# A change to a kernel

A Trainium2 kernel in raw Bass. Each change is traced through the code before it is run; then its result is given, and at the end why.

## The inputs

From the reference program:

~~~python
kernel_name = 'mk_perceiver_d2_seqx_r4_59ca26'
~~~

The reference program's inputs, by name, type and shape:

~~~text
x: float32 [4, 256, 256]
ctx_1024: float32 [4, 4096, 256]
mask_BxSxS2_ik1: int32 [4, 256, 4096]
L0_xattn_Wq: float32 [1024, 256]
L0_xattn_bq: float32 [1024]
L0_xattn_Wk: float32 [1024, 256]
L0_xattn_bk: float32 [1024]
L0_xattn_Wv: float32 [1024, 256]
L0_xattn_bv: float32 [1024]
L0_xattn_Wo: float32 [256, 1024]
L0_xattn_bo: float32 [256]
L0_attn_in_w: float32 [1024, 256]
L0_attn_conv_w: float32 [512, 1, 4]
L0_attn_conv_b: float32 [512]
L0_attn_xproj_w: float32 [48, 512]
L0_attn_dt_w: float32 [512, 16]
L0_attn_dt_b: float32 [512]
L0_attn_A_log: float32 [512, 16]
L0_attn_D: float32 [512]
L0_attn_out_w: float32 [256, 512]
L0_ffn_norm_gamma: float32 [256]
L0_ffn_slot_norm_gamma: float32 [256]
L0_ffn_slot_embeds: float32 [8, 128, 256]
L0_ffn_w1: float32 [8, 256, 1024]
L0_ffn_b1: float32 [8, 1024]
L0_ffn_w2: float32 [8, 1024, 256]
L0_ffn_b2: float32 [8, 256]
L1_xattn_Wq: float32 [256, 256]
L1_xattn_bq: float32 [256]
L1_xattn_Wk: float32 [256, 256]
L1_xattn_bk: float32 [256]
L1_xattn_Wv: float32 [256, 256]
L1_xattn_bv: float32 [256]
L1_xattn_Wo: float32 [256, 256]
L1_xattn_bo: float32 [256]
L1_attn_Wq: float32 [256, 256]
L1_attn_bq: float32 [256]
L1_attn_Wk: float32 [256, 256]
L1_attn_bk: float32 [256]
L1_attn_Wv: float32 [256, 256]
L1_attn_bv: float32 [256]
L1_attn_Wo: float32 [256, 256]
L1_attn_bo: float32 [256]
L1_ffn_w_gate: float32 [768, 256]
L1_ffn_w_up: float32 [768, 256]
L1_ffn_w_down: float32 [256, 768]
~~~

## The kernel

This version passes the check below. Parts that the changes do not touch are left out, as marked.

~~~python
from collections import namedtuple
from contextlib import ExitStack
import concourse.bass as bass
from concourse import mybir
F32 = mybir.dt.float32
F32R = mybir.dt.float32r
BF16 = mybir.dt.bfloat16
I32 = mybir.dt.int32
ALU = mybir.AluOpType
ACT = mybir.ActivationFunctionType
AX = mybir.AxisListType
P = 128
BANK = 512
B = 4
S = 256
D = 256
S2 = 4096
KD = D // P
QT = S // P
NT = B * QT
TOK = B * S
LN_EPS = 1e-5
XN_DH = 16
# ... lines 24 to 29 left out
CH = S2 // BANK
JC = BANK // P
# ... lines 32 to 34 left out
        self.pe, self.act, self.dve, self.pool, self.sp = nc.tensor, nc.scalar, nc.vector, nc.gpsimd, nc.sync
    def sb(self, name, shape, dt=F32, scope=None, side=None):
        return (scope or self.ctx).enter_context(self.nc.sbuf_tensor(name, shape, dt, side=side))
# ... lines 38 to 47 left out
def setup(k):
    k.X = k.sb("x_residual", [P, NT, D])
    k.PS = k.ctx.enter_context(k.nc.psum_tensor("psum", [P, 8, BANK], F32))
# ... lines 51 to 53 left out
    k.zero = k.sb("zero", [P, 1])
    k.ones = k.sb("ones", [P, P])
    k.Y = k.sb("y_normed", [P, NT, D])
    k.YT = k.sb("y_transposed", [P, KD, TOK])
# ... lines 58 to 63 left out
    k.ln = k.sems("ln", "stats aggr root rstd y yt_pe yt_dve yt_act")
    k.sp.dma_start(k.X[:], k.dram["x"].rearrange("b (q p) d -> p (b q) d", p=P)).then_inc(k.io.x_in, 16)
    k.pool.memset(k.ident[:], 0.0)
    k.pool.memset(k.zero[:], 0.0)
    k.pool.memset(k.round[:], FFN_ROUND)
    k.pool.memset(k.ones[:], 1.0)
    k.pool.memset(k.eps[:], LN_EPS).then_inc(k.io.cleared, 1)
    k.pool.wait_ge(k.io.cleared, 1)
    k.pool.affine_select(out=k.ident[:], in_=k.ident[:], compare_op=ALU.not_equal, fill=1.0, base=0,
                         pattern=[[-1, P]], channel_multiplier=1).then_inc(k.io.constants, 1)
    for engine in (k.pe, k.act, k.dve, k.pool):
        engine.wait_ge(k.io.constants, 1)
def first_stats_dve(k):
    k.dve.wait_ge(k.io.x_in, 16)
    for t in range(NT):
        k.dve.bn_stats(k.stats[:, t, :], k.X[:, t, :]).then_inc(k.ln.stats, 1)
def norm_dve(k, l):
    k.dve.wait_ge(k.ln.stats, NT * (l + 1))
    for t in range(NT):
        last = k.dve.bn_aggr(k.mv[:, t, :], k.stats[:, t, :])
    last.then_inc(k.ln.aggr, 1)
    k.dve.wait_ge(k.ln.root, l + 1)
    k.dve.reciprocal(k.rstd[:], k.std[:]).then_inc(k.ln.rstd, 1)
    k.dve.wait_ge(k.ln.rstd, l + 1)
    for t in range(NT):
        k.dve.tensor_scalar(k.Y[:, t, :], k.X[:, t, :], k.mv[:, t, 0:1], k.rstd[:, t:t + 1],
                            ALU.subtract, ALU.mult).then_inc(k.ln.y, 1)
def norm_act(k, l):
    k.act.wait_ge(k.ln.aggr, l + 1)
    k.act.activation(k.std[:], k.mv[:, :, 1], ACT.Sqrt, bias=k.eps[:, 0:1]).then_inc(k.ln.root, 1)
def yt_pe(k, l, n):
    for g in range(NT // 4):
        for c in range(KD):
            for j in range(4):
                if c == 0:
                    k.pe.wait_ge(k.ln.y, NT * l + 4 * g + j + 1)
                last = k.pe.transpose(k.PS[:, KD * g + c, j * P:(j + 1) * P],
                                      k.Y[:, 4 * g + j, c * P:(c + 1) * P], k.ident[:])
            last.then_inc(k.ln.yt_pe, 1)
def yt_dve(k, n):
    for g in range(NT // 4):
        k.dve.wait_ge(k.ln.yt_pe, 4 * n + KD * g + 1)
        k.dve.tensor_copy(k.YT[:, 0, 4 * g * P:4 * (g + 1) * P], k.PS[:, KD * g, :]).then_inc(k.ln.yt_dve, 1)
def yt_act(k, n):
    for g in range(NT // 4):
        k.act.wait_ge(k.ln.yt_pe, 4 * n + KD * g + 2)
        k.act.copy(k.YT[:, 1, 4 * g * P:4 * (g + 1) * P], k.PS[:, KD * g + 1, :]).then_inc(k.ln.yt_act, 1)
def wait_yt(k, engine, n, halves):
    engine.wait_ge(k.ln.yt_dve, 2 * n + halves)
    engine.wait_ge(k.ln.yt_act, 2 * n + halves)
def products(k, out, left, right):
    terms = [(l[i], r[j]) for l, r in zip(left, right) for i, j in ((0, 0), (0, 1), (1, 0))]
    for n, (l, r) in enumerate(terms):
# ... lines 117 to 122 stand in the diff
    def sb(name, shape, dt=F32):
        return k.sb("xw_" + name, shape, dt, scope)
    HK = XW_HK
    t = {n: sb(n, [P, HK]) for n in ("bq", "bk", "bv")}
    t["bvB"], t["bo"] = sb("bv_all_columns", [P, HK, P]), sb("bo", [P, D])
    t["ctxT"] = sb("ctx_transposed_words", [P, CH, 2, KD, BANK], F32R)
    t["ctxN"] = sb("ctx_natural", [P, CH, JC, D])
    raw = [y[:].rearrange("p t d -> p (t d)").rearrange("p (a k s) -> p a k s", a=2, k=KD)[:, a, :, :]
           for y in (k.Y, k.YT) for a in range(2)]
# ... lines 132 to 140 stand in the diff
    t["small"], t["fill"] = sb("small", [P, NT]), sb("fill", [P, NT])
    t["rowC"] = sb("row_constant", [P, D])
    t["qT"], t["q_raw"] = sb("q_folded_words", [P, 2, KD, TOK], F32R), sb("q_folded", [P, KD, BANK])
    t["neg"], t["total"], t["rinv"] = sb("neg_max", [P, NT]), sb("sum", [P, NT]), sb("rsum", [P, NT])
    t["peaks"], t["sums"] = sb("chunk_peaks", [P, 2, CH]), sb("piece_sums", [P, 2, XW_PIECES])
    t["z"], t["zT"] = sb("z", [P, D]), sb("z_transposed", [P, KD, P])
    t["biases"], t["dot"], t["beta"] = sb("bq_times_bk", [P, HK]), sb("bq_dot_bk_partial", [P, 1]), sb("bq_dot_bk", [P, 1])
    return t
def wide_sems(k, clear):
    s = k.sems("xw", "wqk biases bo wvo mask wide bias_dot a_pe a vec_pe vec q_pe q_raw q_hi q_lo small_pe "
                     "small ctx_hi ctx_lo scores filled kept peak neg exp total rinv turned et_act et_dve z_pe z "
                     "zt_pe zt o_pe x m_pe m row_pe row plus stored", clear)
    return s, k.sem_row("xw_ctxT", CH, clear), k.sem_row("xw_ctxN", CH, clear)
def wide_sp(k, t, s, ctxT_in, ctxN_in):
    sp, d = k.sp, k.dram
    def load_words(b, c):
        sp.dma_start(t["raw"](b, c), d["ctxT"][b].rearrange("(k p) s -> p k s", p=P)[
            :, :, c * BANK:(c + 1) * BANK]).then_inc(ctxT_in[c], 16)
    def load_rows(b, c):
        sp.dma_start(t["ctxN"][:, c, :, :], d["ctx_1024"][b, c * BANK:(c + 1) * BANK, :].rearrange(
            "(j p) d -> p j d", p=P)).then_inc(ctxN_in[c], 16)
    def store_words(b, c):
        sp.wait_ge(s.ctx_hi, CH * b + c + 1)
        sp.wait_ge(s.ctx_lo, CH * b + c + 1)
        for a in range(2):
            sp.dma_start(k.ctx_words[b, a].rearrange("(k p) s -> p k s", p=P)[:, :, c * BANK:(c + 1) * BANK],
# ... lines 167 to 177 stand in the diff
        store_words(0, c)
        load_rows(0, c)
    for i in range(NT):
        b = i // QT
        if i % QT == QT - 1 and b + 1 < B:
            for c in range(XW_RAW):
                if b == 0:
                    sp.wait_ge(s.small, 1)
                else:
                    sp.wait_ge(s.ctx_hi, CH * b + c + XW_RAW + 1)
                    sp.wait_ge(s.ctx_lo, CH * b + c + XW_RAW + 1)
                load_words(b + 1, c)
        if i + 1 < NT:
            sp.wait_ge(s.kept, CH * (i + 1))
            load_mask(i + 1)
        if i == 0:
            continue
        j, b = i - 1, (i - 1) // QT
        for c in range(CH):
            if j % QT == QT - 1 and b + 1 < B:
                sp.wait_ge(s.z_pe, CH * j + c + 1)
                load_rows(b + 1, c)
            if j % QT == 0 and b + 1 < B:
                store_words(b + 1, c)
                if c + XW_RAW < CH:
                    load_words(b + 1, c + XW_RAW)
# ... lines 204 to 215 stand in the diff
            pe.wait_ge(s.kept, n - 2)
        if i % QT == 0:
            pe.wait_ge(s.ctx_hi, CH * b + c + 1)
            pe.wait_ge(s.ctx_lo, CH * b + c + 1)
        products(k, PS[:, n % 3, :], [[t["qT"][:, a, kd, i * P:(i + 1) * P] for a in range(2)] for kd in range(KD)],
                 [[t["ctxT"][:, c, a, kd, :] for a in range(2)] for kd in range(KD)]).then_inc(s.scores, 1)
    def turn(i, c):
        half = c // 2 + 4 * i
        if half:
            pe.wait_ge(s.et_dve if c % 2 else s.et_act, half)
        pe.wait_ge(s.exp, XW_PIECES * i + c * XW_PIECES // CH + 1)
        for j in range(JC):
            at = c * BANK + j * P
            last = pe.transpose(PS[:, 3 + c % 2, j * P:(j + 1) * P], t["E"][:, i % 2, at:at + P], k.ident[:])
# ... lines 230 to 244 left out
    def weighted(i):
        b = i // QT
        for c in range(CH):
# ... lines 248 to 250 left out
                z_turned(i - 1)
            if i and c == 3:
                added(i - 1)
            pe.wait_ge(s.et_dve if c % 2 else s.et_act, 4 * i + c // 2 + 1)
            if i % QT == 0:
                pe.wait_ge(ctxN_in[c], 16 * (b + 1))
            if c == 0 and i:
                pe.wait_ge(s.z, i)
            for j in range(JC):
                last = pe.matmul(PS[:, 5, 0:D], t["ET"][:, c % 2, j, :], t["ctxN"][:, c, j, :],
# ... lines 261 to 294 stand in the diff
            scores(i, c)
# ... lines 296 to 303 stand in the diff
            last = pe.matmul(PS[:, 5, 0:D], t["bvB"][:, h, :], t["wo"][:, h, :], start=(h == 0), stop=(h == HK - 1))
        last.then_inc(s.row_pe, 1)
        pe.wait_ge(s.m, 1)
        pe.wait_ge(s.row, 1)
    turn(NT - 1, 0)
    weighted(NT - 1)
    z_turned(NT - 1)
    added(NT - 1)
def wide_act(k, t, s, ctxT_in, ctxN_in):
    act, PS, d = k.act, k.PS, k.dram
    def et_copy(i, c):
# ... lines 315 to 317 left out
        act.copy(t["ET"][:, 0, :, :], PS[:, 3, :].rearrange("p (j q) -> p j q", j=JC)).then_inc(s.et_act, 1)
    def exponentials(i, piece):
        if piece == 0:
# ... lines 321 to 323 left out
        part = t["E"][:, i % 2, piece * S2 // XW_PIECES:(piece + 1) * S2 // XW_PIECES]
        act.activation(part, part, ACT.Exp, bias=t["neg"][:, i:i + 1],
                       accum_out=t["sums"][:, i % 2, piece:piece + 1]).then_inc(s.exp, 1)
    def weighted(i):
        for c in range(CH):
            if c + 1 < CH and c % 2:
                et_copy(i, c + 1)
            if i + 1 < NT and CH - 2 - XW_PIECES <= c < CH - 2:
                exponentials(i + 1, c - (CH - 2 - XW_PIECES))
        act.wait_ge(s.z_pe, CH * (i + 1))
        act.wait_ge(s.rinv, i + 1)
        if i:
            act.wait_ge(s.zt_pe, i)
        act.mul(t["z"][:], PS[:, 5, 0:D], t["rinv"][:, i:i + 1]).then_inc(s.z, 1)
    for n in ("bq", "bk", "bv"):
        act.dma_start(t[n][:], d["L0_xattn_" + n]).then_inc(s.biases, 16)
# ... lines 340 to 361 stand in the diff
        else:
            for piece in range(XW_PIECES):
                exponentials(0, piece)
    et_copy(NT - 1, 0)
    weighted(NT - 1)
def wide_dve(k, t, s, ctxT_in, ctxN_in):
    dve, PS, HK = k.dve, k.PS, XW_HK
    def split_high(b, c):
        dve.wait_ge(ctxT_in[c], 16 * (b + 1))
        if b:
# ... lines 372 to 381 stand in the diff
            dve.wait_ge(s.kept, n + 1)
            dve.tensor_reduce(t["peaks"][:, i % 2, c:c + 1], t["E"][:, i % 2, cols], AX.X, ALU.max).then_inc(s.peak, 1)
    def row_peak(i):
        dve.wait_ge(s.peak, CH * (i + 1))
        dve.tensor_reduce(t["neg"][:, i:i + 1], t["peaks"][:, i % 2, :], AX.X, ALU.max, negate=True).then_inc(s.neg, 1)
    def reciprocal_sum(i):
        dve.wait_ge(s.exp, XW_PIECES * (i + 1))
        dve.tensor_reduce(t["total"][:, i:i + 1], t["sums"][:, i % 2, :], AX.X, ALU.add).then_inc(s.total, 1)
        dve.wait_ge(s.total, i + 1)
# ... lines 391 to 401 left out
    def added(i):
# ... lines 403 to 406 left out
        dve.bn_stats(k.stats[:, i, :], k.X[:, i, :]).then_inc(k.ln.stats, 1)
    def weighted(i):
        b = i // QT
        for c in range(CH):
# ... lines 411 to 414 left out
            if i and c == 3:
                added(i - 1)
            if i + 1 < NT and c == CH - 2 - XW_PIECES:
                row_peak(i + 1)
            if i % QT == 0 and b + 1 < B:
                split_high(b + 1, c)
            if c == 1:
                reciprocal_sum(i)
    first_stats_dve(k)
# ... lines 424 to 462 stand in the diff
        dve.wait_ge(s.bo, 16)
        dve.tensor_tensor(t["rowC"][:], PS[:, 5, 0:D], t["bo"][:], ALU.add).then_inc(s.row, 1)
    weighted(NT - 1)
    z_turned(NT - 1)
    added(NT - 1)
def wide_pool(k, t, s, ctxT_in, ctxN_in):
    def split_low(b, c):
# ... lines 470 to 477 stand in the diff
    for b in range(1, B):
        for c in range(CH):
            split_low(b, c)
def cross_attention_wide(k, clear):
    with ExitStack() as scope:
        t = wide_tiles(k, scope)
        s, ctxT_in, ctxN_in = wide_sems(k, clear)
        for engine in (wide_sp, wide_act, wide_pe, wide_dve, wide_pool):
            engine(k, t, s, ctxT_in, ctxN_in)
# ... lines 487 to 491 left out
def context_scratch(k):
    k.K_words = k.nc.dram_tensor("k_words", (2, B, D, S2), F32, kind="Internal").ap()
    k.ctx_words = k.nc.dram_tensor("ctx_words", (B, 2, D, S2), F32, kind="Internal").ap()
    k.V_all = k.nc.dram_tensor("v_all", (B, CH, P, D // XN_DH // 2, JC * 2 * (XN_DH + 1)), F32, kind="Internal").ap()
def context_tiles(k, scope):
    def sb(name, shape, dt=F32):
        return k.sb("ctx_" + name, shape, dt, scope)
    t = {"bk": sb("bk", [P, KD]), "wk2": sb("wk_words", [P, 2, KD, D], F32R), "wv2": sb("wv_words", [P, 2, KD, D], F32R),
         "minus": sb("minus_identity", [P, P], F32R), "chunk": sb("raw_weights", [P, KD, BANK]),
         "loaded": sb("chunk_words", [P, 2, 2, KD, BANK]), "keys": sb("k_words", [P, 2, 2, BANK], F32R),
         "V": sb("v", [P, D // XN_DH // 2, JC, 2, XN_DH + 1])}
    t["words"] = t["loaded"][:].bitcast(F32R)
    t["wk"], t["wv"] = (t["chunk"][:, i, :].rearrange("p (k n) -> p k n", k=KD) for i in range(2))
# ... lines 505 to 510 left out
class Steps:
    def __init__(self, step):
        self.step, self.at = step, 0
    def upto(self, n):
        while self.at < min(n, CTX_STEPS):
            self.step(self.at)
            self.at += 1
def context_sp(k, t, sems):
    s, kp, kr, ks = sems
    sp, d = k.sp, k.dram
    for name, tile in (("Wk", t["wk"]), ("Wv", t["wv"])):
        sp.dma_start(tile, d[f"L1_xattn_{name}T"].rearrange("(k p) n -> p k n", p=P)).then_inc(s.weights, 16)
    sp.dma_start(t["bk"][:], d["L1_xattn_bk"]).then_inc(s.weights, 16)
    def fetch(i):
        for a in range(2):
            sp.dma_start(t["loaded"][:, i % 2, a, :, :], k.ctx_words[i // CH, a].rearrange("(k p) s -> p k s", p=P)[
                :, :, i % CH * BANK:(i % CH + 1) * BANK]).then_inc((s.in0, s.in1)[i % 2], 16)
    def store_keys(i, m):
        sp.wait_ge(kr[m], 2 * i + 2)
        for word in range(2):
            sp.dma_start(k.K_words[word, i // CH, m * P:(m + 1) * P, i % CH * BANK:(i % CH + 1) * BANK],
# ... lines 532 to 546 left out
def context_pool(k, t, sems):
# ... lines 548 to 551 left out
    for n, (w, w2) in enumerate(((t["wk"], t["wk2"]), (t["wv"], t["wv2"]))):
        pool.tensor_copy(w2[:, 0, :, :], w).then_inc(s.words, 1)
        pool.wait_ge(s.words, 2 * n + 2)
        pool.tensor_tensor(w2[:, 1, :, :], w, w2[:, 0, :, :].bitcast(F32), ALU.subtract).then_inc(s.words, 1)
def context_pe(k, t, sems, bank, free):
    s, kp, kr, ks = sems
    pe, PS = k.pe, k.PS
# ... lines 559 to 569 left out
    def values(i, pair):
        free("values", i, pair)
        for j in range(2):
            at = (2 * pair + j) * P
            last = products(k, PS[:, bank("values", i, pair), j * D:(j + 1) * D],
                            [[t["words"][:, i % 2, a, kd, at:at + P] for a in range(2)] for kd in range(KD)],
# ... lines 576 to 595 left out
def context_act(k, t, sems, bank):
    s, kp, kr, ks = sems
    act = k.act
    def rounded(i, m, n):
# ... lines 600 to 602 left out
        act.activation(t["keys"][:, m, n, :], k.PS[:, bank("keys", i, m), :], ACT.Identity,
                       bias=t["bk"][:, m:m + 1]).then_inc(kr[m], 1)
    def values(i, pair):
# ... lines 606 to 610 left out
        for j in range(2):
            last = act.copy(t["V"][:, :, 2 * pair + j, :, 0:XN_DH],
# ... lines 613 to 658 left out
    half, m, q = mx_unit(new)
# ... lines 660 to 673 left out
def mixer_numbers():
    at = 0
    def context(n):
        nonlocal at
        while at < n:
# ... lines 679 to 682 left out
        half, m, q = mx_unit(new)
# ... lines 684 to 689 left out
    MX_USE.update((use, r) for r, use in enumerate(MX_ORDER))
# ... lines 691 to 702 left out
    def sb(name, shape, dt=F32):
        return k.sb("mx_" + name, shape, dt, scope)
# ... lines 705 to 725 left out
    sp, d = k.sp, k.dram
    sp.dma_start(t["in_w"], d["L0_attn_in_wT"].rearrange("(k p) n -> p k n", p=P)).then_inc(s.in_w, 16)
    sp.wait_ge(s.clear, 3)
    for at in (0, MX_COPY):
# ... lines 730 to 744 left out
        half, m, q = mx_unit(i)
# ... lines 746 to 761 left out
    pe, PS, DT = k.pe, k.PS, MX_DT
# ... lines 763 to 770 left out
        for half in range(2):
# ... lines 772 to 786 left out
        half, m = c // DT, c % DT
# ... lines 788 to 858 left out
def mixer_act(k, t, s, ct, cs):
    act, PS, DT, d = k.act, k.PS, MX_DT, k.dram
    ctx = context_act(k, ct, cs, mx_bank_of)
    norm_act(k, 1)
    act.dma_start(t["A"][:], d["L0_attn_A_log"]).then_inc(s.a_log, 16)
# ... lines 864 to 867 left out
    act.activation(t["A"][:], t["A"][:], ACT.Exp).then_inc(s.aexp, 1)
    act.activation(k.loaded[:, 0:1], k.zero[:], ACT.Silu)
    def gates(m):
        for half in range(2):
# ... lines 872 to 875 left out
        for half in range(2):
# ... lines 877 to 899 left out
    def softplus(c):
        half, m = c // DT, c % DT
        act.wait_ge(s.delta_pe, c + 1)
        act.activation(t["delta"][:, m, half * MX_HALF:(half + 1) * MX_HALF], PS[:, mx_bank_of("step", c), :], ACT.Softplus,
                       bias=t["dt_b"][:, m:m + 1]).then_inc(s.delta, 1)
# ... lines 905 to 909 left out
    def spread(half, q, first):
        for j in range(first, first + MX_NQ):
# ... lines 912 to 915 left out
            act.copy(t["Cb" if of_c else "Bb"][:, n, :], PS[:, mx_bank_of("spread", r), :]).then_inc(s.spread, 1)
    def prepare(i):
        half, m, q = mx_unit(i)
# ... lines 919 to 923 left out
        for j in range(MX_NQ):
            act.activation(t["decay"][i % MX_DECAYS][:, j, :].rearrange("p (b s) -> p b s", b=2)[:, :, 1:], steps,
                           ACT.Exp, scale=t["A"][:, m, q * MX_NQ + j:q * MX_NQ + j + 1]).then_inc(s.dec, 1)
# ... lines 927 to 929 left out
        half, m, q = mx_unit(new)
# ... lines 931 to 945 left out
def mixer_dve(k, t, s, ct, cs):
    dve, PS, DT = k.dve, k.PS, MX_DT
# ... lines 948 to 951 left out
    dve.tensor_scalar(t["A"][:], t["A"][:], -1.0, None, ALU.mult).then_inc(s.a, 1)
# ... lines 953 to 962 left out
    def words(half):
        cols = slice(half * BANK, (half + 1) * BANK)
        dve.wait_ge(s.xproj, half + 1)
        dve.tensor_copy(t["xdbl"][:, cols], PS[:, MX_Y, :]).then_inc(s.xdbl, 1)
        dve.tensor_copy(t["xwords"][:, cols], PS[:, MX_Y, :]).then_inc(s.word_hi, 1)
        dve.wait_ge(s.word_hi, half + 1)
        dve.tensor_tensor(t["xwords"][MX_COPY:, cols], PS[MX_COPY:, MX_Y, :], t["xwords"][MX_COPY:, cols].bitcast(F32),
                          ALU.subtract).then_inc(s.word_lo, 1)
    words(0)
    def changes(c):
        half, m = c // DT, c % DT
# ... lines 974 to 990 left out
        half, m, q = mx_unit(i)
# ... lines 992 to 1001 left out
        half, m, q = mx_unit(i)
# ... lines 1003 to 1026 left out
def mixed_dve(k, s, tile):
# ... lines 1028 to 1030 left out
    k.dve.bn_stats(k.stats[:, tile, :], k.X[:, tile, :]).then_inc(k.ln.stats, 1)
# ... lines 1032 to 1036 left out
        for engine in (mixer_sp, mixer_pool, mixer_act, mixer_pe, mixer_dve):
# ... lines 1038 to 1054 left out
    def sb(name, shape, dt=F32):
        return k.sb("moe_" + name, shape, dt, scope)
# ... lines 1057 to 1077 left out
    sp, d = k.sp, k.dram
# ... lines 1079 to 1111 left out
def moe_pool(k, t, s):
    for e in range(ME_E):
# ... lines 1114 to 1117 left out
        k.pool.tensor_tensor(t["w1"][:, 1, :, :], t["w1_raw"][:], t["w1"][:, 0, :, :].bitcast(F32),
                             ALU.subtract).then_inc(s.w1l, 1)
        k.pool.wait_ge(s.w2h, e + 1)
        k.pool.tensor_tensor(t["w2"][:, 1, :, :], t["w2_raw"][:], t["w2"][:, 0, :, :].bitcast(F32),
                             ALU.subtract).then_inc(s.w2l, 1)
def moe_pe(k, t, s):
    pe, PS = k.pe, k.PS
# ... lines 1125 to 1135 left out
    def tokens_turned():
        pe.wait_ge(k.mx_sems.x, NT)
        for g in range(NT // 4):
            for c in range(KD):
                for j in range(4):
                    if c == 0:
                        pe.wait_ge(k.ln.y, NT * 2 + 4 * g + j + 1)
# ... lines 1143 to 1148 left out
        for half in range(2):
# ... lines 1150 to 1159 left out
    def fill_turned(e):
        pe.wait_ge(s.filled, B * (e + 1))
# ... lines 1162 to 1231 left out
def moe_act(k, t, s):
    act, PS, d = k.act, k.PS, k.dram
    def logits():
        return PS[:, 0:2, :].rearrange("p a n -> p (a n)")
    def split_w1(e):
# ... lines 1237 to 1239 left out
        act.copy(t["w1"][:, 0, :, :], t["w1_raw"][:]).then_inc(s.w1h, 1)
    def split_w2(e):
# ... lines 1242 to 1244 left out
        act.copy(t["w2"][:, 0, :, :], t["w2_raw"][:]).then_inc(s.w2h, 1)
    def fill_weights(e):
# ... lines 1247 to 1249 left out
        for b in range(B):
            cols = slice(b * S, (b + 1) * S)
# ... lines 1252 to 1254 left out
    def raw_logits(e):
        act.copy(t["mixT"][:, e, :], logits()).then_inc(s.lexp, 1)
# ... lines 1257 to 1259 left out
    def sizes(tiles, aggregated, root, size):
        act.wait_ge(*aggregated)
        act.activation(k.std[:, tiles], k.mv[:, tiles, 1], ACT.Sqrt, bias=k.eps[:, 0:1]).then_inc(root, 1)
# ... lines 1263 to 1295 left out
    for e in range(ME_E):
        for m in range(ME_HM):
# ... lines 1298 to 1301 left out
            act.activation(t["H_raw"][:, m % 2, :], PS[:, 2 + h % 3, :], ACT.Gelu,
                           bias=t["b1"][:, e, m:m + 1]).then_inc(s.gelu, 1)
# ... lines 1304 to 1310 left out
def moe_dve(k, t, s):
    dve, PS = k.dve, k.PS
    def logits():
        return PS[:, 0:2, :].rearrange("p a n -> p (a n)")
    def fill_weights(e):
# ... lines 1316 to 1321 left out
        for b in range(B):
            f = t["fill"][:, e % 2, b * S:(b + 1) * S]
            dve.tensor_scalar(f, f, t["fill_r"][:, e, b:b + 1], None, ALU.mult).then_inc(s.filled, 1)
# ... lines 1325 to 1348 left out
    def slot_inputs(e):
        if e:
            dve.wait_ge(s.hpe, ME_HM * e)
        for c in range(KD):
# ... lines 1353 to 1357 left out
            dve.scalar_tensor_tensor(t["slot_in"][:, 1, c, :], PS[:, 6 + use % 2, :], t["gamma"][:, c:c + 1],
                                     t["slot_in"][:, 0, c, :].bitcast(F32), ALU.mult, ALU.subtract).then_inc(s.go, 1)
    def hidden(e):
        if e:
            dve.wait_ge(s.gpe, me_out(e - 1, B - 1) + 1)
        for m in range(ME_HM):
# ... lines 1364 to 1367 left out
            dve.tensor_tensor(t["H"][:, 1, m, :], t["H_raw"][:, m % 2, :], t["H"][:, 0, m, :].bitcast(F32),
                              ALU.subtract).then_inc(s.hlo, 1)
# ... lines 1370 to 1376 left out
    def aggregated(tiles, done):
        dve.wait_ge(k.ln.stats, NT * 2 + tiles.stop)
# ... lines 1379 to 1388 left out
    def normalise(i):
        dve.tensor_scalar(k.Y[:, i, :], k.X[:, i, :], k.mv[:, i, 0:1], k.rstd[:, i:i + 1], ALU.subtract,
                          ALU.mult).then_inc(k.ln.y, 1)
# ... lines 1392 to 1407 left out
    largest_size(later, (k.ln.root, 3), (s.size_1, 1), 5).then_inc(k.ln.rstd, 1)
    dve.wait_ge(k.ln.rstd, 3)
# ... lines 1410 to 1443 left out
def soft_moe(k, clear, late):
    with ExitStack() as scope:
        with ExitStack() as raw:
            t, s = moe_tiles(k, scope, raw), moe_sems(k, clear)
# ... lines 1448 to 1452 left out
XN_W = 32
XN_KT = S2 // P
XN_STEPS = XN_KT // 2
XN_VW = XN_DH + 1
# ... lines 1457 to 1468 left out
XN_KSLOTS, XN_KHALVES = 4, 2
# ... lines 1470 to 1497 left out
    XN_USE.update((use, r) for r, use in enumerate(uses))
# ... lines 1499 to 1510 left out
def narrow_load_keys(k, there, tile, n, half):
    b, pair = n // XN_PAIRS, n % XN_PAIRS
    cols = slice(half * S2 // XN_KHALVES, (half + 1) * S2 // XN_KHALVES)
    k.sp.wait_ge(k.ctx_sems[3][2 * pair // XN_PAIRS], 32 * CH * (b + 1))
    for a in range(2):
        head = slice((2 * pair + a) * XN_DH, (2 * pair + a + 1) * XN_DH)
        for at, word in XN_KEY_ROWS:
            k.sp.dma_start(tile[narrow_rows(a, at, at + XN_DH), cols], k.K_words[word, b, head, cols]).then_inc(there, 16)
# ... lines 1519 to 1523 left out
    for half in range(XN_KHALVES):
        narrow_load_keys(k, k.xn_keys_in[half], k.xn_keys, 0, half)
def narrow_tiles(k, scope):
    def sb(name, shape, dt=F32):
        return k.sb("xn_" + name, shape, dt, scope)
    t = {"wq": sb("wq", [P, KD, D]), "bq": sb("bq", [P, KD]), "wo": sb("wo", [P, KD, D]),
         "bo": sb("bo", [P, D]), "bv": sb("bv", [P, KD]), "bvB": sb("bv_all_columns", [P, KD, P]),
         "row": sb("row_constant", [P, D]), "qx": k.Y[:, 0:KD, :], "qw": sb("q_words", [P, 2, KD, S], F32R),
         "Q": sb("q_stack", [P, 2, XN_PAIRS, S], F32R),
         "K": [k.xn_keys] + [sb(f"k_words{i}", [P, S2]) for i in range(1, XN_KSLOTS)], "V": sb("v", [P, 2, XN_KT * 2 * XN_VW + XN_VPAD]),
         "peaks": sb("peaks", [P, 2, QT, 2, CH]),
# ... lines 1535 to 1543 left out
def narrow_sems(k):
    s = k.sems("xn", "mix_pe mix_r mixed stats aggr root rstd y wq k_ones weights pads zeros made taken qlo q_out q_in top top_read "
# ... lines 1546 to 1548 left out
def narrow_sp(k, t, sems):
    s, keys, values = sems
    sp, d = k.sp, k.dram
# ... lines 1552 to 1568 left out
        for at, word in XN_QUERY_ROWS:
# ... lines 1570 to 1576 left out
    def head_rows(n):
# ... lines 1578 to 1584 left out
        for a in range(2):
            head = 2 * pair + a
            c, first = head * XN_DH // P, head * XN_DH % P
            for half in range(2):
                at = XN_W * (2 * half + a)
# ... lines 1590 to 1594 left out
    def spread_inverses(b):
# ... lines 1596 to 1600 left out
        for c in range(KD):
            heads = Rd[b, c * P // XN_DH:min((c + 1) * P // XN_DH, there)]
            n = heads.shape[0]
            sp.dma_start(t["rsum"][0:n * XN_DH, c, :], heads[:, None, :].to_broadcast([n, XN_DH, S])).then_inc(s.r_in, 16)
    for tile in t["K"]:
        for a in range(2):
            rows = narrow_rows(a, XN_SHIFT, XN_LOW)
            sp.dma_start(tile[rows, :].rearrange("p (c n) -> p c n", n=P),
                         k.ones[rows, None, :].to_broadcast([XN_LOW - XN_SHIFT, S2 // P, P])).then_inc(s.k_ones, 16)
    sp.dma_start(t["wq"][:], d["L1_xattn_WqT"].rearrange("(k p) n -> p k n", p=P)).then_inc(s.wq, 16)
    sp.dma_start(t["bq"][:], d["L1_xattn_bq"]).then_inc(s.wq, 16)
    sp.dma_start(t["wo"][:], d["L1_xattn_WoT"].rearrange("(k p) n -> p k n", p=P)).then_inc(s.weights, 16)
    sp.dma_start(t["bv"][:], d["L1_xattn_bv"]).then_inc(s.weights, 16)
# ... lines 1614 to 1645 left out
def narrow_pool(k, t, sems):
# ... lines 1647 to 1654 left out
    def zeros(b):
        if b >= 2:
            pool.wait_ge(s.made, XN_USE["exp", XN_PAIRS * (b - 1) - 1, XN_STEPS - 1, 1] + 1)
        for a in range(2):
            rows = narrow_rows(a, XN_SHIFT, XN_LOW)
            pool.tensor_copy(t["Q"][rows, b % 2, :, :].rearrange("p r s -> p (r s)"),
                             k.zero[rows, 0:1].to_broadcast([XN_LOW - XN_SHIFT, XN_PAIRS * S])).then_inc(s.zeros, 1)
            pool.wait_ge(s.zeros, 2 * b + a + 1)
    def words(m):
# ... lines 1664 to 1669 left out
        pool.tensor_tensor(t["neg_words"][:, :, :, XN_SHIFT + 1], neg, t["neg_words"][:, :, :, XN_SHIFT].bitcast(F32),
                           ALU.subtract).then_inc(s.words, 1)
# ... lines 1672 to 1681 left out
    def choice():
# ... lines 1683 to 1685 left out
        ones = [ident[:, h, :, XN_DH:XN_VW].to_broadcast([P, 2, XN_DH]) for h in range(2)]
        pool.tensor_tensor(t["choice"][:, 1, :, :], ones[0], ones[1], ALU.add).then_inc(s.choice, 1)
# ... lines 1688 to 1697 left out
        last = pool.tensor_scalar(t["bvB"][:, c, :], k.ones[:], t["bv"][:, c:c + 1], None, ALU.mult)
    last.then_inc(s.wide, 1)
# ... lines 1700 to 1703 left out
    for n in range(XN_N):
# ... lines 1705 to 1725 left out
        if n == CA_FOLD_BIASES:
            pool.wait_ge(k.ca_in, CA_LOADS)
            for c in range(KD):
                pool.tensor_scalar(t["bvB"][:, c, :], k.ones[:], k.ca_weights["bv"][:, c:c + 1], None, ALU.mult)
            pool.tensor_copy(k.ca_weights["wk"][:, :, D], k.ca_weights["bk"][:])
            pool.tensor_tensor(k.ca_weights["bqk"][:], k.ca_weights["bq"][:], k.ca_weights["bk"][:], ALU.mult
                               ).then_inc(k.cf.biases, 1)
    halves(B - 1)
def narrow_pe(k, t, sems):
    s, keys, values = sems
    pe, PS, W = k.pe, k.PS, XN_W
# ... lines 1737 to 1745 left out
        last = pe.matmul(PS[:, narrow_mix_bank(i), 0:D + 1], k.moe_mixT[:, e, i * P:(i + 1) * P],
                         k.moe_out[:, e, i // QT, :], start=(e == 0), stop=(e == ME_E - 1))
# ... lines 1748 to 1752 left out
    def normed(b):
        free("normed", b)
        pe.wait_ge(s.y, QT * (b + 1))
        for c in range(KD):
            for q in range(QT):
                at = (c * QT + q) * P
# ... lines 1759 to 1761 left out
    def query(b):
        free("query", b)
        pe.wait_ge(s.taken, XN_USE["normed", b] + 1)
        if b == 0:
            pe.wait_ge(s.wq, 32)
# ... lines 1767 to 1771 left out
    def row_constant(_):
        free("row", 0)
        pe.wait_ge(s.wide, 1)
# ... lines 1775 to 1794 left out
    def fold(part):
        free("fold", part)
        causal_fold_pe(k, part, PS[:, narrow_bank("fold", part), :], t["bvB"]).then_inc(s.made, 1)
# ... lines 1798 to 1833 left out
    def weighted(n, step):
# ... lines 1835 to 1842 left out
        for half in range(2):
            for a in range(2):
                at = (2 * (2 * step + half) + a) * XN_VW
# ... lines 1846 to 1907 left out
def narrow_act(k, t, sems):
    s, keys, values = sems
    act, PS = k.act, k.PS
# ... lines 1911 to 1913 left out
    def root(b):
        act.wait_ge(s.aggr, b + 1)
        tiles = slice(b * QT, (b + 1) * QT)
        act.activation(k.std[:, tiles], k.mv[:, tiles, 1], ACT.Sqrt, bias=k.eps[:, 0:1]).then_inc(s.root, 1)
    def normed(b):
        act.copy(k.YT[:, :, b * S:(b + 1) * S], made("normed", b).rearrange("p (c s) -> p c s", c=KD)).then_inc(s.taken, 1)
# ... lines 1920 to 1929 left out
    def row_constant(_):
        act.copy(t["row"][:], made("row", 0)[:, 0:D]).then_inc(s.taken, 1)
# ... lines 1932 to 1937 left out
    def projected(b):
# ... lines 1939 to 1941 left out
        act.copy(t["proj"].rearrange("p q d -> p (q d)"), bank).then_inc(s.taken, 1)
# ... lines 1943 to 1946 left out
    def exponentials(n, step, a):
        at = XN_STEPS * n + step
        bank = made("exp", n, step, a)
        if a == 0 and at >= 4:
            act.wait_ge(s.sum, at - 3)
        act.activation(t["weights"][:, step % 4, a, :, :], bank.rearrange("p (t s) -> p t s", t=2), ACT.Exp,
                       scale=XN_SCALE).then_inc(s.taken, 1)
    def accumulated(n):
# ... lines 1955 to 1958 left out
        act.copy(t["sums"][:, n % 2, :], PS[:, XN_ACC, 0:S]).then_inc(s.acc, 1)
    root(0)
    act.copy(t["ident"][:], k.ident[:]).then_inc(s.ident, 1)
    normed(0)
    act.wait_ge(s.wq, 32)
# ... lines 1964 to 1984 left out
def narrow_dve(k, t, sems):
    s, keys, values = sems
    dve, PS = k.dve, k.PS
# ... lines 1988 to 2013 left out
    def projected(b):
# ... lines 2015 to 2019 left out
        for i in range(b * QT, (b + 1) * QT):
            dve.bn_stats(k.stats[:, i, :], k.X[:, i, :]).then_inc(k.ln.stats, 1)
# ... lines 2022 to 2073 left out
    for q in range(QT):
        cols = slice(q * P, (q + 1) * P)
        dve.reciprocal(inverse[:, cols], PS[XN_END:, XN_CHOSEN, S + q * P:S + (q + 1) * P]).then_inc(s.last_den, 1)
# ... lines 2077 to 2080 left out
    for q in range(QT):
# ... lines 2082 to 2085 left out
        dve.bn_stats(k.stats[:, i, :], k.X[:, i, :]).then_inc(k.ln.stats, 1)
# ... lines 2087 to 2091 left out
        for engine in (narrow_sp, narrow_pool, narrow_pe, narrow_act, narrow_dve):
# ... lines 2093 to 2097 left out
def place_ffn_weights(k):
    room, late = k.moe_out[:].rearrange("p e b d -> p (e b d)"), k.moe_mixT[:].rearrange("p e s -> p (e s)")
# ... lines 2100 to 2121 left out
def ffn_rounded_dve(k, n):
# ... lines 2123 to 2126 left out
    dve.tensor_tensor(blocks, blocks, inverse[:, :, None].to_broadcast(spread), ALU.mult).then_inc(k.fw.units, 1)
# ... lines 2128 to 2135 left out
FFN_TURN_ROWS, FFN_TURN_BANK, FFN_TURNS = 3, 4, 4
# ... lines 2137 to 2145 left out
def ffn_turned_act(k, n):
    width = FFN_TURN_ROWS * P
    dst = (k.ffn_upT, k.ffn_gateT)[n]
    for i in range(FFN_TURNS):
        c, r0 = i // KD, i % KD * FFN_TURN_ROWS
        k.act.wait_ge(k.fw.turn_pe, FFN_TURNS * n + i + 1)
        k.act.copy(dst[:, c, r0 * P:r0 * P + width], k.PS[:, FFN_TURN_BANK + i, 0:width]).then_inc(k.fw.turned, 1)
CA_HIDDEN = -3.0e38
CA_SCALE = D ** -0.5
# ... lines 2155 to 2164 left out
def causal_early(k, scope):
    def sb(name, shape):
        return k.sb("ca_" + name, shape, F32, scope, "right")
    k.ca_weights = {n: sb(n, [P, KD, D + (n in ("wq", "wk"))]) for n in ("wq", "wk", "wv", "wo", "G")}
    k.ca_weights.update({n: sb(n, [P, KD]) for n in ("bq", "bk", "bv", "bqk", "cq", "u")})
    k.ca_weights.update({"row": sb("row", [P, D]), "bo": sb("bo", [P, D]), "both": sb("both_biases", [P, 1])})
    k.ca_in = k.semaphore("ca_weights")
    k.cf = k.sems("caf", "biases row")
def causal_early_sp(k):
# ... lines 2174 to 2176 left out
    k.sp.dma_start(k.ca_weights["wo"][:], k.dram["L1_attn_Wo"].rearrange("(k p) n -> p k n", p=P)).then_inc(k.ca_in, 16)
# ... lines 2178 to 2181 left out
def causal_fold_pe(k, part, bank, bvB):
    pe, w = k.pe, k.ca_weights
    if part == 0:
        pe.wait_ge(k.ca_in, CA_LOADS)
        pe.wait_ge(k.cf.biases, 1)
    if part < 4:
        left, right = (("wq", "wk"), ("wv", "wo"))[part // KD]
        cols, c = bank[:, 0:D + (part < KD)], part % KD
        for kd in range(KD):
            last = pe.matmul(cols, w[left][:, kd, c * P:(c + 1) * P], w[right][:, kd, :], start=(kd == 0), stop=(kd == KD - 1))
    elif part == 4:
        for kd in range(KD):
# ... lines 2194 to 2199 left out
        for kd in range(KD):
# ... lines 2201 to 2215 left out
    def sb(name, shape, dt=F32):
        return k.sb("ca_" + name, shape, dt, scope)
# ... lines 2218 to 2221 left out
def causal_sems(k):
    return k.sems("ca", "cleared mask q_pe q v_pe v score_pe masked neg exp rsum at_pe at o_pe plus x")
def causal_pool(k, t, s):
# ... lines 2225 to 2230 left out
    k.pool.tensor_scalar(t["causal"][:], t["causal"][:], t["both"][:, 0:1], None, ALU.add).then_inc(s.mask, 1)
def causal_pe(k, t, s):
    pe, PS = k.pe, k.PS
    def queries(half):
        for c in range(KD):
            if half == 0:
                wait_yt(k, pe, 2, 1)
                pe.wait_ge(k.fw.turned, FFN_TURNS + c + 1)
            else:
                wait_yt(k, pe, 2, 2)
                pe.wait_ge(s.v, c + 1)
            for kd in range(KD):
                last = pe.matmul(PS[:, ca_query_bank(half, c), :], t["G"][:, kd, c * P:(c + 1) * P],
                                 k.YT[:, kd, half * BANK:(half + 1) * BANK], start=(kd == 0), stop=(kd == KD - 1))
            last.then_inc(s.q_pe, 1)
# ... lines 2246 to 2252 left out
        for kd in range(KD):
# ... lines 2254 to 2256 left out
    def scores(i):
        keys, at = ca_keys(i), (i - i % QT) * P
# ... lines 2259 to 2263 left out
        for kd in range(KD):
# ... lines 2265 to 2276 left out
    def outputs(i):
        tiles = i % QT + 1
        pe.wait_ge(s.at, i + 1)
# ... lines 2280 to 2306 left out
def causal_act(k, t, s):
    act, PS = k.act, k.PS
    def query(half, c):
        act.wait_ge(s.q_pe, KD * half + c + 1)
        act.activation(t["q"][:, c, half * BANK:(half + 1) * BANK], PS[:, ca_query_bank(half, c), :], ACT.Identity,
                       bias=t["cq"][:, c:c + 1], scale=CA_SCALE).then_inc(s.q, 1)
# ... lines 2313 to 2338 left out
    dve, PS = k.dve, k.PS
# ... lines 2340 to 2343 left out
        dve.scalar_tensor_tensor(t["A"][:, i, 0:keys], PS[:, ca_bank(CA_S, i), 0:keys], t["V"][:, i, D:D + 1],
                                 t["causal"][:, 2 * P - keys:], ALU.add, ALU.add).then_inc(s.masked, 1)
# ... lines 2346 to 2391 left out
        for engine in (causal_pool, causal_pe, causal_act, causal_dve):
# ... lines 2393 to 2403 left out
    def sb(name, shape, dt=F32):
        return k.sb("ml_" + name, shape, dt, scope)
# ... lines 2406 to 2415 left out
    pe, PS = k.pe, k.PS
# ... lines 2417 to 2422 left out
        for half in range(ML_HALVES):
# ... lines 2424 to 2472 left out
    act, PS = k.act, k.PS
    def rounded(out, v, scale, there):
        act.wait_ge(s.scale, scale + 1)
        act.activation(out, v, ACT.Identity, bias=k.round[:, 0:1], scale=t["scales"][:, scale, 1:2]).then_inc(there, 1)
    def projected(call, first, out, made, there):
        for half in range(ML_HALVES):
# ... lines 2479 to 2515 left out
    dve, PS = k.dve, k.PS
# ... lines 2517 to 2519 left out
    def scale_of(n, parts, there, of=None):
# ... lines 2521 to 2608 left out
        for engine in (mlp_pe, mlp_act, mlp_dve):
# ... lines 2610 to 2665 left out
~~~

## The check

Each version is built for the chip and then run in the instruction-level simulator with its race detector on. The run must end, and the outputs must be finite and agree with the reference within bounds. A version can fail by a data race, a semaphore race, a deadlock, NaN or inf, wrong values, a read of memory that it has not written, or a refusal by the build. The simulator fills memory that was never written with NaN and refuses most reads of bytes that still belong to an earlier tile. The race detector takes semaphore waits and drains, with what follows from them, as order. Queue order serves between TensorE's matmuls and transposes, except in the row-tile case below; on another engine it does not order a compute instruction's write after an earlier compute instruction's read, whatever the distance. It also counts as data races, when nothing orders them, two engines on one PSUM bank and 32-partition quadrant, reads included; two matmuls from different row tiles of one tiling mode into one bank and quadrant; and two Pool instructions in which different Q7 cores both read or both write the same 16 partitions, the cores being counted from each operand's start partition. A wait on an engine's compute instruction covers its earlier compute instructions. Most reads of SBUF or PSUM bytes last written under another tensor's name are refused, padding included.

## Change 1, to the kernel above

~~~diff
--- before.py
+++ after.py
@@ -117,6 +117,7 @@
         last = k.pe.matmul(out, l, r, start=(n == 0), stop=(n == len(terms) - 1))
     return last
 XW_DH, XW_MASKED, XW_PIECES, XW_RAW = 1024, -2.0 ** 15, 4, 4
+XW_SOON = 6
 XW_HK = XW_DH // P
 XW_SCALE = XW_DH ** -0.5
 def wide_tiles(k, scope):
@@ -132,9 +133,11 @@
     first = [t["ctxN"][:, c, :, :].rearrange("p j d -> p (j d)").rearrange("p (k s) -> p k s", k=KD)
              for c in range(CH)]
     t["raw"] = lambda b, c: raw[c % XW_RAW] if b else first[c]
-    t["mask"], t["E"] = sb("mask", [P, S2], I32), sb("scores", [P, 2, S2])
-    t["wq"], t["wk"], t["wv"], t["wo"] = (
-        t["E"][:, n // 2, n % 2 * HK * D:(n % 2 + 1) * HK * D].rearrange("p (k d) -> p k d", k=HK) for n in range(4))
+    t["mask"], room = sb("mask", [P, S2], I32), sb("scores", [P, 2 * S2 + HK])
+    t["E"] = room[:, 0:2 * S2].rearrange("p (a s) -> p a s", a=2)
+    t["wq"], t["wv"], t["wo"] = (room[:, at:at + HK * D].rearrange("p (k d) -> p k d", k=HK)
+                                 for at in (0, 2 * HK * D + HK, 3 * HK * D + HK))
+    t["wk"] = room[:, HK * D:2 * HK * D + HK].rearrange("p (k d) -> p k d", k=HK)
     t["ET"] = sb("weights_transposed", [P, 2, JC, P])
     t["A"], t["M"] = sb("a", [P, KD, D]), sb("m", [P, KD, D])
     t["cq"], t["u"] = sb("cq", [P, KD]), sb("u", [P, KD])
@@ -167,11 +170,11 @@
                          t["ctxT"][:, c, a, :, :].bitcast(F32)).then_inc(s.stored, 16)
     def load_mask(i):
         sp.dma_start(t["mask"][:], d["mask_BxSxS2_ik1"][i // QT, (i % QT) * P:(i % QT + 1) * P, :]).then_inc(s.mask, 16)
-    for n in ("Wq", "Wk"):
-        sp.dma_start(t["w" + n[1]], d["L0_xattn_" + n].rearrange("(k p) d -> p k d", p=P)).then_inc(s.wqk, 16)
-    load_mask(0)
+    for n in ("Wk", "Wq"):
+        sp.dma_start(t["w" + n[1]][:, :, 0:D], d["L0_xattn_" + n].rearrange("(k p) d -> p k d", p=P)).then_inc(s.wqk, 16)
     for c in range(CH):
         load_words(0, c)
+    load_mask(0)
     for n, name in (("wv", "L0_xattn_Wv"), ("wo", "L0_xattn_WoT")):
         sp.dma_start(t[n], d[name].rearrange("(k p) d -> p k d", p=P)).then_inc(s.wvo, 16)
     for c in range(CH):
@@ -204,12 +207,20 @@
     sp.wait_ge(s.stored, 32 * CH * B)
 def wide_pe(k, t, s, ctxT_in, ctxN_in):
     pe, PS, HK = k.pe, k.PS, XW_HK
-    def folded(left, right):
+    def folded(left, right, outs):
+        for c, out in enumerate(outs):
+            for h in range(HK):
+                last = pe.matmul(out, left[:, h, c * P:(c + 1) * P], right[:, h, :], start=(h == 0), stop=(h == HK - 1))
+        return last
+    def queries(half):
+        wait_yt(k, pe, 0, half + 1)
         for c in range(KD):
-            for h in range(HK):
-                last = pe.matmul(PS[:, 4, c * D:(c + 1) * D], left[:, h, c * P:(c + 1) * P], right[:, h, :],
-                                 start=(h == 0), stop=(h == HK - 1))
-        return last
+            if half:
+                pe.wait_ge(s.q_raw, KD * (half - 1) + c + 1)
+            for kd in range(KD):
+                last = pe.matmul(PS[:, 6 + c, :], t["A"][:, kd, c * P:(c + 1) * P],
+                                 k.YT[:, kd, half * BANK:(half + 1) * BANK], start=(kd == 0), stop=(kd == KD - 1))
+            last.then_inc(s.q_pe, 1)
     def scores(i, c):
         n, b = CH * i + c, i // QT
         if n >= 3:
@@ -261,34 +272,32 @@
                                  start=(c + j == 0), stop=(c == CH - 1 and j == JC - 1))
             last.then_inc(s.z_pe, 1)
     yt_pe(k, 0, 0)
+    pe.wait_ge(s.biases, 48)
     pe.wait_ge(s.wqk, 32)
-    folded(t["wq"], t["wk"]).then_inc(s.a_pe, 1)
-    pe.wait_ge(s.biases, 48)
-    pe.wait_ge(s.bias_dot, 2)
+    pe.wait_ge(k.ln.yt_dve, 1)
+    for h in range(HK):
+        last = pe.matmul(PS[0:1, 0, 0:D], t["bq"][:, h:h + 1], t["wk"][:, h, 0:D], start=(h == 0), stop=(h == HK - 1))
+    last.then_inc(s.vec_pe, 1)
+    pe.wait_ge(s.bias_dot, 1)
+    folded(t["wq"], t["wk"], [PS[:, 4 + c, 0:D + 1] for c in range(KD)]).then_inc(s.a_pe, 1)
+    pe.wait_ge(s.bias_dot, 3)
+    pe.wait_ge(s.vec, 1)
+    pe.wait_ge(k.ln.yt_act, 1)
     for c in range(KD):
-        for col, left, right in ((c, t["wk"], t["bq"]), (KD + c, t["wq"], t["bk"])):
-            for h in range(HK):
-                pe.matmul(PS[:, 5, col:col + 1], left[:, h, c * P:(c + 1) * P], right[:, h:h + 1],
-                          start=(h == 0), stop=(h == HK - 1))
-    pe.matmul(PS[:, 5, 4:5], k.ones[:], t["dot"][:], start=True, stop=True).then_inc(s.vec_pe, 1)
+        pe.matmul(PS[:, 1, c:c + 1], t["z"][0:1, c * P:(c + 1) * P], k.ones[0:1, 0:1], start=True, stop=True)
+    pe.matmul(PS[:, 1, KD:KD + 1], k.ones[:], t["dot"][:], start=True, stop=True).then_inc(s.vec_pe, 1)
     pe.wait_ge(s.a, 1)
-    for half in range(TOK // BANK):
-        wait_yt(k, pe, 0, half + 1)
-        for c in range(KD):
-            if half:
-                pe.wait_ge(s.q_raw, KD * (half - 1) + c + 1)
-            for kd in range(KD):
-                last = pe.matmul(PS[:, 6 + c, :], t["A"][:, kd, c * P:(c + 1) * P],
-                                 k.YT[:, kd, half * BANK:(half + 1) * BANK], start=(kd == 0), stop=(kd == KD - 1))
-            last.then_inc(s.q_pe, 1)
-    pe.wait_ge(s.vec, 1)
+    queries(0)
+    pe.wait_ge(s.vec, 2)
     for q in range(NT):
         for kd in range(KD):
             last = pe.matmul(PS[:, 5, q:q + 1], k.YT[:, kd, q * P:(q + 1) * P], t["u"][:, kd:kd + 1],
                              start=(kd == 0), stop=(kd == KD - 1))
     last.then_inc(s.small_pe, 1)
-    pe.wait_ge(s.q_lo, 4)
+    pe.wait_ge(s.q_lo, KD)
     for i in range(NT):
+        if i == 1:
+            pe.wait_ge(s.q_lo, 2 * KD)
         for c in range(CH):
             if i and c == CH - 1:
                 turn(i - 1, 0)
@@ -296,8 +305,9 @@
         if i:
             weighted(i - 1)
             continue
+        queries(1)
         pe.wait_ge(s.wvo, 32)
-        folded(t["wv"], t["wo"]).then_inc(s.m_pe, 1)
+        folded(t["wv"], t["wo"], [PS[:, 4, c * D:(c + 1) * D] for c in range(KD)]).then_inc(s.m_pe, 1)
         pe.wait_ge(s.small, 1)
         pe.wait_ge(s.wide, 1)
         for h in range(HK):
@@ -340,22 +350,34 @@
     act.dma_start(t["bo"][:], d["L0_xattn_bo"].rearrange("(a d) -> a d", a=1).partition_broadcast(P)).then_inc(s.bo, 16)
     norm_act(k, 0)
     yt_act(k, 0)
-    act.wait_ge(s.vec, 1)
-    for half in range(TOK // BANK):
+    def first_high(c):
+        act.wait_ge(ctxT_in[c], 16)
+        act.copy(t["ctxT"][:, c, 0, :, :], t["raw"](0, c)).then_inc(s.ctx_hi, 1)
+    def queries(half):
         for c in range(KD):
             act.wait_ge(s.q_pe, KD * half + c + 1)
             if half:
                 act.wait_ge(s.q_lo, KD * (half - 1) + c + 1)
             act.activation(t["q_raw"][:, c, :], PS[:, 6 + c, :], ACT.Identity, bias=t["cq"][:, c:c + 1],
                            scale=XW_SCALE).then_inc(s.q_raw, 1)
+    for c in range(XW_SOON):
+        first_high(c)
+    act.wait_ge(s.vec, 2)
+    queries(0)
+    for c in range(XW_SOON, CH):
+        first_high(c)
     act.wait_ge(s.small, 2)
     for i in range(NT):
         if i == 1:
             act.wait_ge(s.row, 1)
         if i >= 2:
             act.wait_ge(s.turned, CH * (i - 1))
-        act.activation(t["E"][:, i % 2, :], k.zero[:, 0:1].to_broadcast([P, S2]), ACT.Identity,
-                       bias=t["fill"][:, i:i + 1]).then_inc(s.filled, 1)
+        for piece in range(1 if i else XW_PIECES):
+            width = S2 // (1 if i else XW_PIECES)
+            act.activation(t["E"][:, i % 2, piece * width:(piece + 1) * width], k.zero[:, 0:1].to_broadcast([P, width]),
+                           ACT.Identity, bias=t["fill"][:, i:i + 1]).then_inc(s.filled, 1)
+        if i == 0:
+            queries(1)
         if i:
             et_copy(i - 1, 0)
             weighted(i - 1)
@@ -372,10 +394,23 @@
             dve.wait_ge(s.scores, CH * (QT * b - 1) + c + 1)
             dve.wait_ge(s.stored, 32 * CH * b)
         dve.tensor_copy(t["ctxT"][:, c, 0, :, :], t["raw"](b, c)).then_inc(s.ctx_hi, 1)
+    def first_low(c):
+        dve.wait_ge(s.ctx_hi, c + 1)
+        dve.tensor_tensor(t["ctxT"][:, c, 1, :, :], t["raw"](0, c), t["ctxT"][:, c, 0, :, :].bitcast(F32),
+                          ALU.subtract).then_inc(s.ctx_lo, 1)
+    def queries(half):
+        cols = slice(half * BANK, (half + 1) * BANK)
+        for c in range(KD):
+            n = KD * half + c + 1
+            dve.wait_ge(s.q_raw, n)
+            dve.tensor_copy(t["qT"][:, 0, c, cols], t["q_raw"][:, c, :]).then_inc(s.q_hi, 1)
+            dve.wait_ge(s.q_hi, n)
+            dve.tensor_tensor(t["qT"][:, 1, c, cols], t["q_raw"][:, c, :], t["qT"][:, 0, c, cols].bitcast(F32),
+                              ALU.subtract).then_inc(s.q_lo, 1)
     def scores(i):
-        dve.wait_ge(s.filled, i + 1)
         dve.wait_ge(s.mask, 16 * (i + 1))
         for c in range(CH):
+            dve.wait_ge(s.filled, XW_PIECES + i if i else c * XW_PIECES // CH + 1)
             n, cols = CH * i + c, slice(c * BANK, (c + 1) * BANK)
             dve.wait_ge(s.scores, n + 1)
             dve.copy_predicated(t["E"][:, i % 2, cols], t["mask"][:, cols], PS[:, n % 3, :]).then_inc(s.kept, 1)
@@ -424,39 +459,41 @@
     norm_dve(k, 0)
     yt_dve(k, 0)
     dve.wait_ge(s.biases, 48)
-    for h in range(HK):
-        last = dve.tensor_scalar(t["bvB"][:, h, :], k.ones[:], t["bv"][:, h:h + 1], None, ALU.mult)
-    last.then_inc(s.wide, 1)
+    dve.tensor_copy(t["wk"][:, :, D], t["bk"][:]).then_inc(s.bias_dot, 1)
     dve.tensor_tensor(t["biases"][:], t["bq"][:], t["bk"][:], ALU.mult).then_inc(s.bias_dot, 1)
-    dve.wait_ge(s.bias_dot, 1)
+    dve.wait_ge(s.bias_dot, 2)
     dve.tensor_reduce(t["dot"][:], t["biases"][:], AX.X, ALU.add).then_inc(s.bias_dot, 1)
+    first_low(0)
+    first_low(1)
+    dve.wait_ge(s.vec_pe, 1)
+    dve.tensor_copy(t["z"][0:1, :], PS[0:1, 0, 0:D]).then_inc(s.vec, 1)
+    for c in range(2, XW_SOON - 1):
+        first_low(c)
     dve.wait_ge(s.a_pe, 1)
-    dve.tensor_copy(t["A"][:], PS[:, 4, :].rearrange("p (c n) -> p c n", c=KD)).then_inc(s.a, 1)
-    for c in range(CH):
-        split_high(0, c)
-    dve.wait_ge(s.vec_pe, 1)
-    dve.tensor_scalar(t["cq"][:], PS[:, 5, 0:KD], XW_SCALE, None, ALU.mult)
-    dve.tensor_copy(t["u"][:], PS[:, 5, KD:2 * KD])
-    dve.tensor_copy(t["beta"][:], PS[:, 5, 4:5]).then_inc(s.vec, 1)
-    for half in range(TOK // BANK):
-        cols = slice(half * BANK, (half + 1) * BANK)
-        for c in range(KD):
-            n = KD * half + c + 1
-            dve.wait_ge(s.q_raw, n)
-            dve.tensor_copy(t["qT"][:, 0, c, cols], t["q_raw"][:, c, :]).then_inc(s.q_hi, 1)
-            dve.wait_ge(s.q_hi, n)
-            dve.tensor_tensor(t["qT"][:, 1, c, cols], t["q_raw"][:, c, :], t["qT"][:, 0, c, cols].bitcast(F32),
-                              ALU.subtract).then_inc(s.q_lo, 1)
+    dve.tensor_copy(t["A"][:], PS[:, 4:4 + KD, 0:D]).then_inc(s.a, 1)
+    dve.tensor_copy(t["u"][:], PS[:, 4:4 + KD, D])
+    dve.wait_ge(s.vec_pe, 2)
+    dve.tensor_scalar(t["cq"][:], PS[:, 1, 0:KD], XW_SCALE, None, ALU.mult)
+    dve.tensor_copy(t["beta"][:], PS[:, 1, KD:KD + 1]).then_inc(s.vec, 1)
+    first_low(XW_SOON - 1)
+    queries(0)
+    first_low(XW_SOON)
     dve.wait_ge(s.small_pe, 1)
     dve.tensor_scalar(t["small"][:], PS[:, 5, 0:NT], t["beta"][:, 0:1], -XW_SCALE, ALU.add, ALU.mult).then_inc(s.small, 1)
     dve.wait_ge(s.small, 1)
     dve.tensor_scalar(t["fill"][:], t["small"][:], XW_MASKED, None, ALU.add).then_inc(s.small, 1)
+    for c in range(XW_SOON + 1, CH):
+        first_low(c)
     for i in range(NT):
         scores(i)
         if i:
             weighted(i - 1)
             continue
         row_peak(0)
+        queries(1)
+        for h in range(HK):
+            last = dve.tensor_scalar(t["bvB"][:, h, :], k.ones[:], t["bv"][:, h:h + 1], None, ALU.mult)
+        last.then_inc(s.wide, 1)
         dve.wait_ge(s.m_pe, 1)
         dve.tensor_copy(t["M"][:], PS[:, 4, :].rearrange("p (c n) -> p c n", c=KD)).then_inc(s.m, 1)
         dve.wait_ge(s.row_pe, 1)
@@ -470,8 +507,6 @@
         k.pool.wait_ge(s.ctx_hi, CH * b + c + 1)
         k.pool.tensor_tensor(t["ctxT"][:, c, 1, :, :], t["raw"](b, c), t["ctxT"][:, c, 0, :, :].bitcast(F32),
                              ALU.subtract).then_inc(s.ctx_lo, 1)
-    for c in range(CH):
-        split_low(0, c)
     k.pool.wait_ge(s.row, 1)
     for i in range(NT):
         k.pool.tensor_tensor(k.X[:, i, :], k.X[:, i, :], t["rowC"][:], ALU.add).then_inc(s.plus, 1)
~~~

### Trace

1. Hunks in order.
 - `XW_SOON = 6` is added.
 - `scores` becomes `room`, [P, 8200]. E is 0:8192, wq 0:2048, wk 2048:4104 (row 257), wv 4104:6152, wo 6152:8200.
 - SP loads Wk before Wq, and the mask after the word chunks.
 - PE: `folded` takes outputs, `queries(half)` is factored out, the bq row goes to bank 0, the fold to banks 4 and 5, the column turn to bank 1. `queries(1)` moves behind scores of tile 0.
 - ACT: `first_high` splits batch 0, the fill of tile 0 comes in 4 pieces, `queries(1)` follows it.
 - DVE: `first_low`, copy of bk into wk's column D, per-chunk waits on `filled`, `queries(1)` after `row_peak(0)`, `bvB` later.
 - Pool: `split_low(0, c)` is dropped.

2. Layout of `room`. wk ends at 2048 + 8*257 = 4104, so its last 8 elements lie in E[:, 1]. Could a fill hit them early? Tile 1's fill follows `act.wait_ge(s.row, 1)`, and `row` follows `row_pe`, behind every weight matmul. Tile 0's fill follows `act.wait_ge(s.small, 2)`, which needs `small_pe`, later on PE than the fold. The fills are ordered.

3. The bq row. lhsT is bq[:, h:h+1], giving M = 1, and rhs is wk[:, h, 0:256], so PS[0:1, 0, 0:256] is Wk^T bq as a row. Bank 0 was read by the first `yt_dve` copy, and PE waits `yt_dve` 1. DVE's write of column D meanwhile touches other bytes. The copy to z[0:1, :] is followed by `vec` 1, and K = 1 matmuls with `k.ones[0:1, 0:1]` turn it into bank 1, after `yt_act` 1. Column values match the old `cq`.

4. The fold. Output is [128, 257] fp32, 1028 bytes, inside one bank. Column 256 is Wq^T bk, the old `u`. PE waits `bias_dot` 1, so bk's column is present. DVE's `u` copy carries no increment of its own, but `vec` 2 comes later on DVE, and PE waits it before writing bank 5 for `small_pe`. The bank is safe.

5. Does the small matmul read an unfinished YT[:, 1, 512:]? `queries(0)` only waits one half. DVE's `first_low(0)` waits `ctx_hi` 1, which ACT raises after both `yt_act` copies, and DVE's `vec` 1 follows that. PE waits `vec` 1, so the second half has landed. YT[:, 0, 512:] is older on DVE than `bias_dot` 3.

6. Semaphores with two producers. `ctx_hi` gets 1..8 from ACT and 9 onward from DVE, and DVE has waited 8 in `first_low(7)`. `ctx_lo` gets 1..8 from DVE, then Pool, which first waits `row` 1, raised after them. Neither set mixes. `filled`: tile 0 c=0,1 waits 1, c=7 waits 4; tile 1 waits 5, tile 7 waits 11, and ACT totals 4 + 7 = 11.

7. Progress. The batch-0 chunks depend only on SP loads already issued. ACT does chunks 0..5, then waits `vec` 2, which needs `first_low` 0..4 and PE. `queries(0)` then needs `a`. DVE's `first_low(6)` needs ACT's chunk 6, issued after `queries(0)`, whose `q_raw` needs no DVE step for half 0. PE's scores need `q_lo` 2. `queries(1)` on PE needs `q_raw` 1 and 2, on ACT `q_lo` 1 and 2. No cycle appears.

8. The moved read in `queries(1)`. It reads `k.YT[:, kd, half * BANK:(half + 1) * BANK]` for half 1, kd 0 and 1, that is columns 512..1023 of both rows. Who else owns those bytes? `raw` takes `(k.Y, k.YT) for a in range(2)`: raw[2] is YT[:, 0, :] and raw[3] is YT[:, 1, :]. For b >= 1 `load_words(b, c)` lands in `raw[c % XW_RAW]`.

9. When does SP issue the first such load? At i = 0, i % 2 is 0, so no loads occur; SP waits `kept` 8, issues `load_mask(1)` and continues. At i = 1, i % QT == 1 and b = 0, so for c = 0..3 it runs `sp.wait_ge(s.small, 1)` and `load_words(1, c)`. Chunks 2 and 3 overwrite all of YT.

10. Is that ordered behind `queries(1)`? In the old version both halves were multiplied before `small_pe`, so `small` 1 implied every YT read was over. Now `small_pe` is issued between `queries(0)` and scores of tile 0. The other wait, `kept` 8, implies `scores` 8. PE raises that in scores(0, 7), and `queries(1)` is issued after it. A wait covers earlier compute instructions of the engine, not these later ones. Earlier SP waits, `ctx_hi` 8 and `ctx_lo` 8 from `store_words(0, 7)`, are older still. SP names neither `q_pe` 4, `q_raw` nor `q_lo` there.

11. Could a transitive path help? DVE's eighth `kept` precedes `row_peak(0)` and its `queries(1)`, so DVE gives nothing. ACT enters SP's chain through `filled` 4, issued before its own `queries(1)`. No edge leads from PE's four second-half matmuls to the DMAs. Since `queries(1)` for c = 0 starts around scores 8 but the group for c = 1 is also pending, the overlap may be narrow in time, yet an unordered DMA write against a PE read is a race whatever the timing. If the words land early, q would be wrong too.

12. Remaining places. Before the batch-1 loads, the Y part of `raw` is only read by the transposes, long before `small`. `load_rows(0, c)` overwrites batch 0's raw view after `ctx_hi` and `ctx_lo` c+1, covering ACT and DVE readers. Bank 4's second fold follows `queries(1)` and `vec` 2, so DVE's reads are over. Scores on banks 0, 1 and 2 follow `vec` 2 and `bias_dot` 3, which close the DVE readers.

13. Weighing: the space, counts, banks and progress checks hold. The one fault is the DMA of batch 1's chunks 2 and 3 into `y_transposed`, guarded by `small` 1 and `kept` 8, against PE's second-half query matmuls. It exists on every schedule, so the race detector should report it before any value is compared. The forecast is a data race.

Verdict before the run: it fails with a data race (chance of passing: 4 in 100).

### Result

The version failed with a data race.

~~~text
RaceCondition: Single-core race (core 0)
WRITE(y_transposed) without proper synchronization with prior op READ(y_transposed) which is PE instruction #114, but this WRITE is only synchronized with PE instructions through #111. The current op is SDMA packets on HWDGE queue of SP (qSPDynamicHW) engines 0,1,2,3,4,5,6,7,8,9,10,11,12,13,14,15 (#41 on engine 0).
Prior Instruction I-705 :  PE Matmult wait:S[xw_q_raw]>=2 out=[dt.float32@psum_set+3584:[[4096, 128], [1, 512]]] in=[dt.float32@y_transposed_set+512:[[2048, 128], [1, 512]], dt.float32@xw_a_set+128:[[512, 128], [1, 128]]] start_tensor_calc=True stop_tensor_calc=False tile_size=(128, 128) tile_position=(0, 0) 
Current Instruction I-123 :  SP DMACopy wait:S[xw_small]>=1 out=[dt.float32@y_transposed_set:[[2048, 128], [512, 2], [1, 512]]] in=[dt.float32@in_ctxT_set+1049600:[[4096, 128], [524288, 2], [1, 512]]] queue=qSPDynamicHW mode=Copy oob_is_err=True cce_op=AluOpType.bypass single_packet=False ant_dge_precooked=True  update:S[xw_ctxT2]+=16
~~~

## Trying a fix

Steps 8 to 10 found it: I-123 writes `y_transposed` for `xw_ctxT2` after `xw_small` 1, while I-705, in `queries(1)` behind `xw_q_raw` 2, reads offset 512. SP is ordered only through PE #111, not #114. The loads need the fourth `q_pe`.

~~~diff
--- before.py
+++ after.py
@@ -186,5 +186,5 @@
             for c in range(XW_RAW):
                 if b == 0:
-                    sp.wait_ge(s.small, 1)
+                    sp.wait_ge(s.q_pe, 2 * KD)
                 else:
                     sp.wait_ge(s.ctx_hi, CH * b + c + XW_RAW + 1)
~~~

The fourth `q_pe` sits on the last matmul of `queries(1)`, and that wait covers the small matmuls and every earlier read of Y and YT. `queries(1)` needs no batch-1 chunk, so no cycle arises, and exactly four increments exist. The remaining risk is a later fault that the early stop hid, perhaps in a left-out line; the printed banks and counts hold, so a pass is likely. Chance of passing: 88 in 100.

The patched version passed the check.

The pass confirms the wait for `q_pe` 4 as the missing order; the patched version was not run on a chip. The patch cures the fault and keeps every part of the change. It gives up an overlap: chunks 0 and 1 land in `k.Y`, which `queries(1)` does not read, so only the loads of chunks 2 and 3 need the new wait, and `small` 1 could stay for the first two.

## Why change 1 failed

The deciding rule comes from the check's description: a wait on an engine's compute instruction covers its earlier compute instructions, not later ones. In the passing kernel both halves of the query product were issued before the `small_pe` matmuls, so `small` 1 covered them. A chip could be harmed too: the Trainium skill's architecture page calls unsynchronised access to the same memory a real hazard, and early words would corrupt the second half of q.

The trace in hindsight. Steps 8 to 11 decided it and hold: the bytes of `raw[2]`, the two SP guards, and the place of `queries(1)` behind them. The result settles the question of step 11 about a transitive path for chunk 2: there is none. Chunk 3 against YT[:, 1, :] follows from the same code but is not named by the message. One clause of step 7 is false as written: `q_raw` of half 0 does need DVE, through `a` and `vec` 2, but DVE raises both before `first_low(6)`, so the finding of no cycle stands. The trace named no second fault, and the pass of the patched version agrees with its closed checks of banks, counts and progress in the simulator only.

To carry over. When a change moves reads of a buffer later on one engine, list every later writer of the same bytes, views under other names included, and check that at least one wait or explicit drain ahead of each writer, directly or through other engines, is met only after the moved reads.
